# A change to a kernel

A Trainium2 kernel in raw Bass. Each change is traced through the code before it is run; then its result is given, and at the end why.

## The inputs

From the reference program:

~~~python
kernel_name = 'mk_conv_seq_d4_conv_nhwc768_r2_fec910'
~~~

The reference program's inputs, by name, type and shape:

~~~text
x: float32 [2, 64, 64, 384]
L0_conv_w1: float32 [2, 8, 48, 48]
L0_conv_b1: float32 [2, 8, 48]
L0_conv_w2: float32 [2, 8, 48, 48]
L0_conv_b2: float32 [2, 8, 48]
L1_conv_w1: float32 [2, 8, 48, 48]
L1_conv_b1: float32 [2, 8, 48]
L1_conv_w2: float32 [2, 8, 48, 48]
L1_conv_b2: float32 [2, 8, 48]
L2_conv_w1: float32 [8, 48, 48, 2]
L2_conv_b1: float32 [8, 48, 2]
L2_conv_w2: float32 [8, 48, 48, 2]
L2_conv_b2: float32 [8, 48, 2]
L3_conv_w1: float32 [2, 8, 48, 48]
L3_conv_b1: float32 [2, 8, 48]
L3_conv_w2: float32 [2, 8, 48, 48]
L3_conv_b2: float32 [2, 8, 48]
~~~

## The kernel

This version passes the check below. Parts that the changes do not touch are left out, as marked.

~~~python
import numpy as np
B, H, W, C = 2, 64, 64, 384
NB = 8
BS = C // NB
P = 128
NT = C // P
HP = H // 2
KW = W // 2 + 1
Q = 64
TOK = H * W
MODES = KW * H
BANK = 512
UNIT = 2 * BANK
UNITS = 4
HALF = 64
ROWS = HALF + BS
PAIRS = NB // 2
LAMBDA = 0.01
GROUPS = [7, 7, 7, 6, 6]
PASS_GROUPS = len(GROUPS)
PASSES = 2 * B
PASS_C = C // 2
PASS_PAIRS = PAIRS // 2
PASS_STEPS = PASS_GROUPS * PASS_PAIRS
PASS_ROWS = PASS_PAIRS * ROWS
STEPS = 2 * PASS_STEPS
ALL_STEPS = B * STEPS
ALL_GROUPS = PASSES * PASS_GROUPS
STEP_COLS = 2 * H * max(GROUPS)
ITEMS = 2 * PASS_GROUPS
X_PARTS = 4
X_HP = HP // X_PARTS
S1_UNITS = 2 * X_PARTS
FLIP_UNITS = 4
FLIP_HP = HP // FLIP_UNITS
FOLD = C // 2
FOLD_ROWS = FOLD // 2
Y_SLOTS = 3
STAGE_SLOTS, BM_SLOTS, D_SLOTS, TURN_SLOTS, AN_SLOTS = 3, 3, 2, 2, 2
# ... lines 40 to 42 left out
OUT_SLOTS = 4
PREP_OPERANDS, PREP_STEPS = 10, 18
PREP_ROUND = 10
A_ROUNDS, C_ROUNDS = ALL_STEPS + 6, ALL_STEPS + L3_LAG + 3
def step_of(s):
    m = s % STEPS
    q = m % PASS_STEPS // PASS_PAIRS
    return q, m // PASS_STEPS * PASS_PAIRS + m % PASS_PAIRS, sum(GROUPS[:q]), GROUPS[q]
def step_at(i, q, g):
    return i * STEPS + g // PASS_PAIRS * PASS_STEPS + q * PASS_PAIRS + g % PASS_PAIRS
def group_of(e):
    q = e % PASS_GROUPS
    return e // PASS_GROUPS, q, sum(GROUPS[:q]), GROUPS[q]
def columns_of(e):
    _, q, k0, nk = group_of(e)
    return (0, nk - 1) if q == 0 else (k0 - 1, k0 + nk - 1)
def bank_columns(e, part, half):
    c0, c1 = columns_of(e)
    lo, hi = ((0, 4), (4, c1 - c0))[part]
    mid = lo + (hi - lo + 1) // 2
    return ((lo, mid), (mid, hi))[half]
# ... lines 64 to 72 stand in the diff
        if r < ALL_STEPS:
            o += [("S2", r)]
        if 0 <= r - 4 < ALL_STEPS:
            o += [("TA", r - 4)]
        for p in range(1, PASSES):
            if 0 <= r - first_transform_round(p) < X_PARTS:
                o += [("S1", p, 2 * (r - first_transform_round(p)))]
        for p in range(PASSES - 1):
            if 0 <= r - flip_round(p) < FLIP_UNITS:
                o += [("6A", p, 0, r - flip_round(p))]
        if 0 <= r - 1 < ALL_STEPS:
            o += [("S3", r - 1)]
        if 0 <= r - 6 < 2 * ALL_GROUPS:
            o += [("5A", (r - 6) // 2, (r - 6) % 2)]
        if 0 <= r - 2 < ALL_STEPS:
            o += [("S4", r - 2)]
        for p in range(1, PASSES):
            if 0 <= r - first_transform_round(p) < X_PARTS:
                o += [("S1", p, 2 * (r - first_transform_round(p)) + 1)]
        for p in range(PASSES - 1):
            if 0 <= r - flip_round(p) < FLIP_UNITS:
                o += [("6A", p, 1, r - flip_round(p))]
        if r == PREP_ROUND:
            o += [("PR",)]
# ... lines 97 to 104 stand in the diff
            if 2 <= z + 1 < ITEMS:
                o += [("CF", z + 1, 0)]
            o += [("H2", z, 0)]
        if z >= 2:
            o += [("CI", z - 2, 0)]
        if z < ITEMS:
            o += [("H1", z, 2), ("H1", z, 3)]
            if 2 <= z + 1 < ITEMS:
                o += [("CF", z + 1, 1)]
        if z >= 2:
            o += [("CI", z - 2, 1)]
        if z < ITEMS:
            o += [("H2", z, 1)]
    for r in range(C_ROUNDS):
        if r < ALL_STEPS:
            o += [("3L2", r)]
        if 0 <= r - L3_LAG - 3 < 2 * ALL_GROUPS:
            o += [("5C", (r - L3_LAG - 3) // 2, (r - L3_LAG - 3) % 2)]
        if 0 <= r - L3_LAG < ALL_STEPS:
            o += [("3L3", r - L3_LAG)]
        if r < ALL_STEPS:
            o += [("4L2", r)]
        for p in range(PASSES - 1):
            if 0 <= r - last_inverse_round(p) < S1_UNITS:
                o += [("6C", p, r - last_inverse_round(p))]
        if 0 <= r - L3_LAG < ALL_STEPS:
            o += [("4L3", r - L3_LAG)]
        if 0 <= r - L3_LAG - 1 < ALL_STEPS:
            o += [("TC", r - L3_LAG - 1)]
    o += [("6C", PASSES - 2, v) for v in range(C_ROUNDS - last_inverse_round(PASSES - 2), S1_UNITS)]
    o += [("6C", PASSES - 1, v) for v in range(S1_UNITS)]
    return o
class Plan:
    VECTOR = {"PR", "TA"}
    SCALAR = {"S2", "S3", "H1", "3L2", "3L3", "TC"}
# ... lines 140 to 150 left out
def constants():
# ... lines 152 to 169 left out
    h = np.array([HP * j + X_HP // 2 * x + m for x in range(2 * X_PARTS) for j in range(2) for m in range(X_HP // 2)])
    none = np.zeros_like(re)
    def by_part(re, im):
        return np.stack([re[h].reshape(2 * X_PARTS, -1, 2 * H), im[h].reshape(2 * X_PARTS, -1, 2 * H)], 1).reshape(P, 2 * H)
# ... lines 174 to 176 left out
    for s in (sh, -sh):
        zr, zi = np.concatenate([ch, -s]), np.concatenate([s, ch])
        none = np.zeros_like(zr)
        inv.append([np.stack([a.reshape(P, 2, HP), b.reshape(P, 2, HP)], 2).reshape(P, P)
# ... lines 181 to 199 left out
    for m in range(2):
        for col in range(P):
            kc = BS * (2 * m + col // HALF) + col % HALF
            for part, of in enumerate((cos, sin)):
                w = 64 * of(n * kc, C)
                w[FOLD] *= 0.5
                for t in range(2):
                    rows = FOLD_ROWS + t
                    fwd_c[0:rows, t, part, m, col] = w[t * FOLD_ROWS:t * FOLD_ROWS + rows]
                if col % HALF <= BS:
                    inv_c[col, m, part] = of(n * kc, C) / (B * H * W * C / 32)
    parts = {"dft_w": dft_w, "identity": np.eye(P), "dft_h": dft_h, "inv_h": inv_h, "inv_h_flip": inv_h_flip,
             "inv_w": inv_w, "inv_w_flip": inv_w_flip}
    parts = {n: a.reshape(P, -1).astype(np.float32) for n, a in parts.items()}
    return parts, fwd_c.reshape(FOLD_ROWS + 1, -1).astype(np.float32), inv_c.reshape(P, -1).astype(np.float32)
STAGE_COLS = X_HP * PASS_ROWS
W3, W4 = 2 * PAIRS * ROWS, NB * 2 * HALF
FWD, INV, V3, V4 = 2 * 2 * 2 * P, 2 * 2 * (FOLD + 1), 2 * PAIRS * ROWS, NB * HALF
def build(nc, x, consts, fwd_c_dram, inv_c_dram, conv_w3, conv_w4, conv_bias, l1_w3, l1_bias, l1_q, l1_e, l1_t,
# ... lines 219 to 227 left out
    with ctx:
        def sb(name, n):
            return ctx.enter_context(nc.sbuf_tensor(name, [P, n], F32))
        def sem(name):
            return ctx.enter_context(nc.semaphore(name))
        def dram(name, shape):
            return nc.dram_tensor(name, shape, F32, kind="Internal").ap()
        spectrum = dram("spectrum", (B, C + 1, KW, 2, H))
        flipped = dram("flipped", (B, C, MODES))
        update = dram("update", (B, 2, FOLD + 1, MODES))
        rows_along_w = dram("rows_along_w", (PASSES, P, HP, PASS_ROWS))
        rows_along_h = dram("rows_along_h", (2 * PASSES, 4, HP, HP, PASS_C))
        first_mix = dram("first_mix", (P, V3))
        second_mix = dram("second_mix", (ROWS, V4))
        X_AT, STAGE_AT = 0, X_PARTS * X_HP * PASS_C
        BM_AT, BM_COLS = STAGE_AT + STAGE_SLOTS * STAGE_COLS, max(GROUPS) * PASS_ROWS
        TURN_COLS = max(GROUPS) * PASS_C
        G_COLS = HP * PASS_C
# ... lines 246 to 248 left out
        RG = sb("RG", 2 * G_COLS)
# ... lines 250 to 263 left out
        def X(k):
            at = X_AT + k * X_HP * PASS_C
            return RX[:, at:at + X_HP * PASS_C]
        def stage(p, k):
            at = STAGE_AT + (p * X_PARTS + k) % STAGE_SLOTS * STAGE_COLS
            return RX[:, at:at + STAGE_COLS]
        def Bm(e):
            at = BM_AT + e % BM_SLOTS * BM_COLS
            lo, hi = columns_of(e)
            return RX[:, at:at + (hi - lo) * PASS_ROWS].rearrange("p (k r) -> p k r", r=PASS_ROWS)
        def D(e):
            at = e % D_SLOTS * TURN_COLS
            return RD[:, at:at + GROUPS[e % PASS_GROUPS] * PASS_C].rearrange("p (k c) -> p k c", c=PASS_C)
        def turned(e):
            at = (D_SLOTS + e % TURN_SLOTS) * TURN_COLS
            lo, hi = columns_of(e)
# ... lines 280 to 301 left out
        OUT_COLS = X_HP * PASS_C
        def out_slot(p, k):
            at = (p * X_PARTS + k) % OUT_SLOTS * OUT_COLS
# ... lines 305 to 312 left out
        def y(m, side):
            n = 2 * 2 * H * GROUPS[m // 2]
            at = m % Y_SLOTS * 4 * STEP_COLS + side * n
# ... lines 316 to 330 left out
        assert Y_SLOTS * 4 * STEP_COLS <= BM_AT and b_at + 2 * PAIRS * N + 2 * N <= BM_AT + BM_SLOTS * BM_COLS
# ... lines 332 to 352 left out
        prep, prep_at, at = {}, {}, 0
        for name, n in (("va0", NB // 2 * BS), ("va1", NB // 2 * BS), ("vn0", NB // 2 * BS), ("vn1", NB // 2 * BS),
                        ("vas", NB // 2 * BS), ("vad", NB // 2 * BS), ("vns", NB // 2 * BS), ("vnd", NB // 2 * BS),
                        ("v", V3), ("q0", NB * ROWS), ("q1", NB * ROWS), ("q", NB * ROWS),
                        ("e0", NB * BS), ("e1", NB * BS), ("d", NB * BS), ("e", NB * BS),
                        ("t0", NB * BS), ("t1", NB * BS), ("w4", V4)):
            prep[name] = RG[:, at:at + n]
            prep_at[name] = at
            at += n
        assert at <= 2 * G_COLS
        psum = ctx.enter_context(nc.psum_tensor("psum", [P, UNITS * UNIT], F32))
        def unit(key):
            at = plan.unit[key] % UNITS * UNIT
            return psum[:, at:at + UNIT]
        def banks(key):
            return unit(key).rearrange("p (a n) -> p a n", a=2)
        filled = sem("filled")
        vec_emptied = sem("vec_emptied")
        act_emptied = sem("act_emptied")
        dft_w_loaded = sem("dft_w_loaded")
        consts_loaded = sem("consts_loaded")
        lambda_set = sem("lambda_set")
# ... lines 375 to 380 stand in the diff
        prep_loaded = sem("prep_loaded")
        prep_zeroed = sem("prep_zeroed")
        prep_step = sem("prep_step")
        prep_stored = sem("prep_stored")
        conv_loaded = [sem(f"conv_loaded{n}") for n in range(3)]
        conv_signed = sem("conv_signed")
        fwd_loaded = sem("fwd_loaded")
        mix_loaded = sem("mix_loaded")
        folded = sem("folded")
        updated = sem("updated")
        modes_stored = [sem(f"modes_stored{s}") for s in range(A_SLOTS)]
        flipped_stored = [sem(f"flipped_stored{s}") for s in range(AN_SLOTS)]
        zero_stored = sem("zero_stored")
        zero_set = sem("zero_set")
        y_loaded = [sem(f"y_loaded{s}") for s in range(Y_SLOTS)]
        y_summed = sem("y_summed")
        y_joined = sem("y_joined")
        an_loaded = [[sem(f"an_loaded{b}{half}") for half in range(2)] for b in range(2)]
        s_folded = sem("s_folded")
        s_joined = sem("s_joined")
        result_stored = [sem(f"result_stored{b}") for b in range(B)]
        modes_loaded = [sem(f"modes_loaded{s}") for s in range(C_SLOTS)]
        update_loaded = [sem(f"update_loaded{s}") for s in range(R_SLOTS)]
        out_stored = [sem(f"out_stored{s}") for s in range(OUT_SLOTS)]
        def wait_filled(eng, key):
            eng.wait_ge(filled, plan.unit[key] + 1)
        def wait_emptied(eng, key):
            if key in plan.vec:
                eng.wait_ge(vec_emptied, plan.vec[key])
            if key in plan.act:
                eng.wait_ge(act_emptied, plan.act[key])
        def wait_modes_stored(eng, s):
            eng.wait_ge(modes_stored[s % A_SLOTS], 32 * (s // A_SLOTS + 1))
        def wait_last_modes_stored(eng):
            for s in range(ALL_STEPS - A_SLOTS, ALL_STEPS):
# ... lines 416 to 428 stand in the diff
        def spectrum_rows(b):
            c0 = b * BS + (b >= NB // 2)
            return slice(c0, c0 + BS)
        def updates_a(s):
            return s + 1
        def c_updates():
            counts, k = {}, ALL_STEPS
            for r in range(ALL_STEPS + L3_LAG):
                if r == 0:
                    for s in (0, 1):
                        k += 1
                        counts["J", s] = k
                if r + 2 < ALL_STEPS:
                    k += 1
                    counts["J", r + 2] = k
                if r < ALL_STEPS:
                    k += 1
                    counts["L2", r] = k
                if r >= L3_LAG:
                    k += 1
                    counts["L3", r - L3_LAG] = k
            return counts
        c_count = c_updates()
        def wait_updated_c(eng, *key):
# ... lines 453 to 458 stand in the diff
            first, n_first = const_at["dft_w"]
            assert first == 0
# ... lines 461 to 478 stand in the diff
            def store_turned(e):
                lo, hi = columns_of(e)
                for x in range(4):
                    sp.dma_start(rows_along_h[group_of(e)[0], x, lo:hi].rearrange("k h c -> h k c"),
                                 turned(e)[x * HP:(x + 1) * HP]).then_inc(turned_stored[e % TURN_SLOTS], 16)
            def wait_g_free(p):
                if p == 0:
                    sp.wait_ge(prep_stored, 32)
                elif p in (2, 3):
                    wait_filled(sp, ("6A", p - 2, PASS_PAIRS - 1, FLIP_UNITS - 1))
                elif p in (4, 5):
                    wait_filled(sp, ("CI", ITEMS - 1, 1))
                elif p in (6, 7):
                    wait_filled(sp, ("6C", p - 6, S1_UNITS - 1))
            def load_g(p):
                wait_g_free(p)
                wait_turned_stored(sp, PASS_GROUPS * (p + 1) - 2)
                wait_turned_stored(sp, PASS_GROUPS * (p + 1) - 1)
# ... lines 497 to 508 stand in the diff
            for k in range(X_PARTS):
                load_x(0, k)
            sp.dma_start(const[:, n_first:], consts[:, n_first:]).then_inc(consts_loaded, 16)
            sp.dma_start(RW[:, 0:W3], conv_w3[0]).then_inc(conv_loaded[0], 16)
            sp.dma_start(RW[0:ROWS, W3:W3 + W4], conv_w4[0]).then_inc(conv_loaded[0], 16)
            sp.dma_start(RW[0:ROWS, W3 + W4:], conv_bias[0]).then_inc(conv_loaded[0], 16)
            sp.dma_start(l1_bias_sb, l1_bias).then_inc(conv_loaded[0], 16)
            def load_prep(name, src):
                parts, n_rows, cols = src.shape
                dst = RG[0:n_rows, prep_at[name]:prep_at[name] + parts * cols]
                sp.dma_start(dst.rearrange("p (a c) -> p a c", c=cols), src.rearrange("a p c -> p a c")
                             ).then_inc(prep_loaded, 16)
            def load_y(m):
                q, i = m // 2, m % 2
                if m >= Y_SLOTS:
                    sp.wait_ge(y_joined, 2 * B * ((m - Y_SLOTS) // 2 + 1))
                for g in range(PAIRS):
                    wait_modes_stored(sp, step_at(i, q, g))
                nk, k0 = GROUPS[q], sum(GROUPS[:q])
                loaded = y_loaded[m % Y_SLOTS]
                for side in range(2):
                    src = spectrum[i, side * FOLD:(side + 1) * FOLD, k0:k0 + nk].rearrange("(t p) k a h -> p t (k a h)", t=2)
                    dst = y(m, side)[0:FOLD_ROWS].rearrange("p t k a h -> p t (k a h)")
                    sp.dma_start(dst, src).then_inc(loaded, 16)
                n = nk * 2 * H
                last = spectrum[i, C:C + 1, k0:k0 + nk].rearrange("c k a h -> c (k a h)")
                at = m % Y_SLOTS * 4 * STEP_COLS
                for part in range(4):
                    sp.dma_start(RX[FOLD_ROWS:FOLD_ROWS + 1, at + part * n:at + (part + 1) * n], last).then_inc(loaded, 16)
            def load_an(z):
                q, b = z // 2, z % 2
                n0, n = sum(GROUPS[:q]) * H, GROUPS[q] * H
                src = flipped[b].rearrange("(g s c) n -> s c g n", s=2, c=BS)
                for half in range(2):
                    g = slice(half * PASS_PAIRS, (half + 1) * PASS_PAIRS)
                    for s in range(2):
                        sp.dma_start(an[b][s * HALF:s * HALF + BS, g, 0:n], src[s, :, g, n0:n0 + n]
                                     ).then_inc(an_loaded[b][half], 16)
            def load_conv(n):
                a = conv_at[n]
                sp.dma_start(a[:, 0:W3], conv_w3[n]).then_inc(conv_loaded[n], 16)
# ... lines 550 to 556 stand in the diff
                load_x(1, k)
            load_prep("q0", l1_q)
            load_prep("e0", l1_e)
            load_prep("t0", l1_t)
# ... lines 561 to 590 stand in the diff
                    sp.dma_start(v4[0:ROWS], second_mix).then_inc(mix_loaded, 16)
                    sp.dma_start(inv_c, inv_c_dram).then_inc(mix_loaded, 16)
# ... lines 593 to 602 stand in the diff
            load_an(1)
            load_conv(2)
            for z in range(ITEMS - 2):
                wait_filled(sp, ("H1", z, PAIRS - 1))
                load_an(z + 2)
                if z + 4 < ITEMS:
                    load_y(z + 4)
            def load_step(s):
                q, g, k0, nk = step_of(s)
                i = s // STEPS
                if s >= C_SLOTS:
                    wait_filled(sp, ("TC", s - C_SLOTS))
                dst = modes_c(s).rearrange("p (k a h) -> p k a h", a=2, h=H)
                for b in range(2):
                    sp.dma_start(dst[b * HALF:b * HALF + BS], spectrum[i, spectrum_rows(2 * g + b), k0:k0 + nk]
                                 ).then_inc(modes_loaded[s % C_SLOTS], 16)
                if s >= R_SLOTS:
                    wait_updated_c(sp, "J", s - R_SLOTS)
                sp.wait_ge(result_stored[i], 48 * (q + 1))
                dst = update_c(s).rearrange("p (a n) -> p a n", a=2)
                n0, cols = k0 * H, nk * H
                for b in range(2):
                    upper = g // 2
                    c0 = (2 * g + b) * BS - upper * (FOLD - 1)
                    rows = slice(b * HALF, b * HALF + BS)
                    for a in range(2):
                        sp.dma_start(dst[rows, a], update[i, a ^ upper, c0:c0 + BS, n0:n0 + cols]
                                     ).then_inc(update_loaded[s % R_SLOTS], 16)
            sp.wait_ge(y_joined, 2 * ITEMS)
            for r in range(-5, C_ROUNDS):
                if r + 5 < ALL_STEPS:
                    load_step(r + 5)
                e = (r - L3_LAG - 4) // 2
                if r % 2 == 0 and 0 <= e < ALL_GROUPS:
                    for part in range(2):
                        wait_emptied(sp, ("5C", e, part))
                    store_turned(ALL_GROUPS + e)
# ... lines 640 to 646 stand in the diff
        def _(pool):
            def store_an(p, g):
                wait_emptied(pool, ("6A", p, g, FLIP_UNITS - 1))
                c0 = p % 2 * PASS_C + g * (PASS_C // 2)
                pool.dma_start(flipped[p // 2, c0:c0 + PASS_C // 2], AN(p, g)
                               ).then_inc(flipped_stored[(p * PASS_PAIRS + g) % AN_SLOTS], 16)
            for m in range(STAGE_SLOTS):
                at = STAGE_AT + m * STAGE_COLS
                pad = RX[:, at:at + STAGE_COLS].rearrange("p (m r) -> p m r", r=ROWS)[:, :, BS:HALF]
                nc.gpsimd.memset(pad, 0.0).then_inc(pads_zeroed, 1)
            zeros = RN[0:KW, 0:2 * H]
            nc.gpsimd.memset(zeros, 0.0).then_inc(zero_set, 1)
# ... lines 659 to 664 stand in the diff
                s = r - 3
                if 0 <= s < ALL_STEPS:
                    i, (q, g, k0, nk) = s // STEPS, step_of(s)
                    stored = modes_stored[s % A_SLOTS]
                    src = modes_a(s).rearrange("p (k a h) -> p k a h", a=2, h=H)
                    pool.wait_ge(updated, updates_a(s))
                    for b in range(2):
                        pool.dma_start(spectrum[i, spectrum_rows(2 * g + b), k0:k0 + nk], src[b * HALF:b * HALF + BS]
                                       ).then_inc(stored, 16)
                if r == PREP_ROUND + 1:
                    pool.wait_ge(prep_step, PREP_STEPS)
                    pool.dma_start(first_mix, prep["v"]).then_inc(prep_stored, 16)
                    pool.dma_start(second_mix, prep["w4"][0:ROWS]).then_inc(prep_stored, 16)
                for p in range(PASSES - 1):
                    if r == flip_round(p) + FLIP_UNITS:
                        for g in range(PASS_PAIRS):
                            store_an(p, g)
            for g in range(PASS_PAIRS):
                store_an(PASSES - 1, g)
            for z in range(ITEMS):
                q, b = z // 2, z % 2
                n0, n = sum(GROUPS[:q]) * H, GROUPS[q] * H
                for t in range(2):
                    wait_emptied(pool, ("CI", z, t))
                for sign in range(2):
                    dst = update[b, sign, 0:FOLD, n0:n0 + n].rearrange("(t p) n -> p t n", t=2)
                    pool.dma_start(dst, result[b][0:FOLD_ROWS, :, sign, 0:n]).then_inc(result_stored[b], 16)
                last = update[b, :, FOLD:FOLD + 1, n0:n0 + n].rearrange("s c n -> c s n")
                pool.dma_start(last, result[b][FOLD_ROWS:FOLD_ROWS + 1, 1, :, 0:n]).then_inc(result_stored[b], 16)
            for p in range(PASSES):
                for k in range(X_PARTS):
                    wait_emptied(pool, ("6C", p, 2 * k))
                    wait_emptied(pool, ("6C", p, 2 * k + 1))
                    pool.dma_start(out[p, k], out_slot(p, k)).then_inc(out_stored[(p * X_PARTS + k) % OUT_SLOTS], 16)
            for s in range(OUT_SLOTS):
                pool.wait_ge(out_stored[s], 16 * (PASSES * X_PARTS // OUT_SLOTS))
        @block.tensor
        def _(pe):
# ... lines 703 to 707 left out
            def s1(p, v):
                key, k = ("S1", p, v), v // 2
# ... lines 710 to 713 left out
                for to in range(2):
                    at = (to * X_HP // 2 + v % 2 * 2) * PASS_C
# ... lines 716 to 741 left out
            def mix_first(key, layer, n, src):
# ... lines 743 to 745 left out
                for a in range(2):
                    for b in range(2):
                        rows = slice(b * HALF, b * HALF + BS)
                        dst = bank[0:ROWS, b * BANK:b * BANK + nk * H].rearrange("p (k h) -> p k h", h=H)
                        mm = nc.tensor.matmul(dst, w3[layer][rows, a, g], src[rows, :, a], start=a == 0, stop=a == 1)
# ... lines 751 to 762 left out
            def turn(key, n, src):
# ... lines 764 to 769 left out
            def s5(key, matrix, stage, first):
                _, e, part = key
                if part == 0:
# ... lines 773 to 775 left out
                for half in range(2):
                    lo, hi = bank_columns(e, part, half)
                    dst = bank[:, half * BANK:half * BANK + (hi - lo) * PASS_C].rearrange("p (k c) -> p k c", c=PASS_C)
                    d = D(first + e)
                    if e % PASS_GROUPS == 0 and lo == 0:
                        nc.tensor.matmul(dst[:, 0], matrix[:, P:2 * P], d[:, 0], start=True, stop=False)
                        nc.tensor.matmul(dst[:, 0], matrix[:, 2 * P:3 * P], d[:, 1], start=False, stop=True)
                        mm = nc.tensor.matmul(dst[:, 1:], matrix[:, 0:P], d[:, 2:hi + 1], start=True, stop=True)
                    else:
                        at = lo + (e % PASS_GROUPS == 0)
                        mm = nc.tensor.matmul(dst, matrix[:, 0:P], d[:, at:at + hi - lo], start=True, stop=True)
# ... lines 787 to 798 left out
            def s6c(key):
                _, p, v = key
                if v == 0:
                    pe.wait_ge(g_loaded[p % 2], g_uses(PASSES + p))
                bank = take(key)
                n, k = 2 * PASS_C, v // 2
                for to in range(2):
                    h = k * X_HP + to * X_HP // 2 + v % 2 * 2
                    for j in range(2):
                        rows = slice(j * HALF, (j + 1) * HALF)
                        dst = bank[to * HALF:(to + 1) * HALF, j * BANK:j * BANK + n].rearrange("p (h c) -> p h c", c=PASS_C)
                        mm = nc.tensor.matmul(dst, inv_w[rows], G(p)[rows, h:h + 2], start=True, stop=True)
                mm.then_inc(filled, 1)
            def cf(z, m):
# ... lines 813 to 816 left out
                for part in range(2):
                    for t in range(2):
                        rows = slice(0, FOLD_ROWS + t)
                        mm = nc.tensor.matmul(bank[:, part * BANK:part * BANK + n], fwd_c_view[rows, t, part, m],
                                              uv[d][rows, part, t, 0:n], start=t == 0, stop=t == 1)
                mm.then_inc(filled, 1)
            def h1(z, g):
                key, q, b = ("H1", z, g), z // 2, z % 2
# ... lines 825 to 837 left out
            def h2(z, h):
                key, q = ("H2", z, h), z // 2
                n = GROUPS[q] * H
                wait_emptied(pe, ("H1", z, 2 * h + 1))
# ... lines 842 to 848 left out
            def ci(z, h):
# ... lines 850 to 854 left out
                for part in range(2):
                    for g in range(2):
                        mm = nc.tensor.matmul(bank[0:FOLD_ROWS + h, part * BANK:part * BANK + n],
                                              inv_c_view[:, g, part, cols], s_sum[b][:, part, g, 0:n],
# ... lines 859 to 861 left out
            for key in plan.order:
                stage = key[0]
                if stage == "S1":
# ... lines 865 to 878 left out
                elif stage == "TA":
                    _, s = key
                    pe.wait_ge(updated, updates_a(s))
                    turn(key, s, modes_a(s))
                elif stage == "5A":
                    s5(key, cst("inv_h_flip"), "TA", 0)
                elif stage == "6A":
# ... lines 886 to 890 left out
                elif stage == "H1":
                    h1(*key[1:])
                elif stage == "H2":
# ... lines 894 to 912 left out
                elif stage == "TC":
                    _, s = key
                    wait_updated_c(pe, "L3", s)
                    turn(key, s, modes_c(s))
                elif stage == "5C":
                    s5(key, cst("inv_h"), "TC", ALL_GROUPS)
                elif stage == "6C":
                    s6c(key)
        def s1_views(key, j):
            _, p, v = key
            n = 2 * PASS_ROWS
            at = j * (STAGE_COLS // 2) + v % 2 * n
            dst = stage(p, v // 2)[:, at:at + n].rearrange("p (m r) -> p m r", r=ROWS)
            dst = bass.AP(dst.tensor, dst.offset, [list(dst.ap[0]), [ROWS, n // ROWS], [HALF, 2], [1, BS]])
            return dst, banks(key)[:, j, 0:2 * PASS_C].rearrange("p (m b c) -> p m b c", b=2, c=BS)
        def turn_views(key, first):
# ... lines 929 to 932 left out
            dst = D(first + s // PASS_PAIRS)[:, :, c0:c0 + 2 * BS].rearrange("p k (b c) -> p k b c", b=2)
            return dst, src
        def s5_views(key, half, first):
            _, e, part = key
            lo, hi = bank_columns(e, part, half)
            src = banks(key)[:, half, 0:(hi - lo) * PASS_C].rearrange("p (k c) -> p k c", c=PASS_C)
            return turned(first + e)[:, lo:hi], src
        def s6a_views(key, half):
# ... lines 941 to 943 left out
            dst = AN(p, g).rearrange("p (w j h) -> p h j w", j=2, h=HP)[:, h0:h0 + n]
            return dst, banks(key)[0:PASS_C // 2, half, 0:n * 2 * KW].rearrange("p (h j w) -> p h j w", j=2, w=KW)
# ... lines 946 to 950 left out
        def o_views(key, n, slot):
            nk = step_of(n)[3]
            dst = shrunk(slot, nk)[0:ROWS].rearrange("p (a n) -> p a n", a=2)
            return dst, banks(key)[0:ROWS, :, 0:nk * H]
        def wait_stage_free(eng, key):
            _, p, v = key
            if p == 0 and v == 0:
                eng.wait_ge(pads_zeroed, STAGE_SLOTS)
            m = p * X_PARTS + v // 2 - STAGE_SLOTS
            if v % 2 == 0 and m >= 0:
                wait_stage_stored(eng, m // X_PARTS, m % X_PARTS)
        def wait_turn_free(eng, e):
            if e >= TURN_SLOTS:
                wait_turned_stored(eng, e - TURN_SLOTS)
        def wait_an_free(eng, key):
            _, p, g, v = key
            if p == 0 and v == 0:
                eng.wait_ge(zero_stored, 16 * B)
            if p > 0 and v == 0:
                wait_flipped_stored(eng, p - 1, g)
        def wait_out_free(eng, key):
            _, p, v = key
            if p == 0 and v == 0:
                for b in range(B):
                    eng.wait_ge(result_stored[b], 48 * PASS_GROUPS)
            m = p * X_PARTS + v // 2 - OUT_SLOTS
            if v % 2 == 0 and m >= 0:
                eng.wait_ge(out_stored[m % OUT_SLOTS], 16 * (m // OUT_SLOTS + 1))
        @block.scalar
        def _(act):
            def copy(dst, src):
                return nc.scalar.activation(dst, src, ACT.Copy)
# ... lines 983 to 991 left out
            def above(key, n, slot):
                dst, src = o_views(key, n, slot)
                wait_filled(act, key)
                nc.scalar.activation(dst, src, ACT.Relu, bias=minus_lambda_l0 if key[0] == "S4" else minus_lambda
                                     ).then_inc(act_emptied, 1)
            act.wait_ge(lambda_set, 2)
            for key in plan.order:
# ... lines 999 to 1001 left out
                if stage == "S1":
# ... lines 1003 to 1022 left out
                elif stage in ("5A", "5C"):
                    at = 0 if stage == "5A" else ALL_GROUPS
# ... lines 1025 to 1027 left out
                elif stage == "6A":
# ... lines 1029 to 1038 left out
                elif stage == "H1":
# ... lines 1040 to 1046 left out
                elif stage == "H2":
                    _, z, h = key
                    n = GROUPS[z // 2] * H
                    dst = shrunk(h, GROUPS[z // 2]).rearrange("p (a n) -> p a n", a=2)
                    if z > 0:
                        act.wait_ge(vec_emptied, plan.vec["H2", z - 1, h])
                    wait_filled(act, key)
                    nc.scalar.activation(dst, banks(key)[:, :, 0:n], ACT.Relu, bias=minus_lambda_l1
                                         ).then_inc(act_emptied, 1)
                elif stage == "CI":
# ... lines 1057 to 1061 left out
                    elif h == 0:
                        for g in range(PASS_PAIRS):
                            wait_flipped_stored(act, PASSES - 1, g)
# ... lines 1065 to 1080 left out
                elif stage == "TC":
                    _, s = key
                    e = s // PASS_PAIRS
                    if s == 0:
                        for b in range(B):
                            act.wait_ge(result_stored[b], 48 * PASS_GROUPS)
# ... lines 1087 to 1089 left out
                    copy(*turn_views(key, ALL_GROUPS)).then_inc(act_emptied, 1)
# ... lines 1091 to 1095 left out
        def _(vec):
            def copy(dst, src):
                return nc.vector.tensor_copy(dst, src)
# ... lines 1099 to 1111 left out
            def add_to(modes, s, src, edges, edge_scale):
# ... lines 1113 to 1119 left out
                last = nc.vector.tensor_tensor(m[:, :, k], m[:, :, k], src[:, :, k], ALU.add)
                if edges:
                    vec.wait_ge(folded, folds_done)
                    for a in range(2):
                        z = folds[0:ROWS, a * edges * H:(a + 1) * edges * H].rearrange("p (k h) -> p k h", h=H)
                        last = nc.vector.scalar_tensor_tensor(out=m[:, a, 0:edges], in0=z, scalar=edge_scale,
# ... lines 1126 to 1129 left out
                last.then_inc(updated, 1)
            def shrink(key, n, slot):
                dst, src = o_views(key, n, slot)
                vec.wait_ge(act_emptied, plan.act[key])
                nc.vector.scalar_tensor_tensor(out=dst, in0=src, scalar=LAMBDA / 64 if key[0] == "S4" else LAMBDA, in1=dst, op0=ALU.add, op1=ALU.min
# ... lines 1135 to 1167 left out
            def halve_v():
# ... lines 1169 to 1171 left out
                for s, lo, part in ((0, 0, vas), (0, HALF, vad), (1, 0, vnd), (1, HALF, vns)):
                    step(nc.vector.tensor_scalar(v[:, s, :, lo:lo + BS], part, 0.5, None, ALU.mult))
# ... lines 1174 to 1189 left out
            def sign(layer):
                vec.wait_ge(conv_loaded[layer], 64 if layer == 0 else 48)
                part = w3[layer][:, 1, :, 0:BS]
                nc.vector.tensor_scalar(part, part, -1.0, None, ALU.mult).then_inc(conv_signed, 1)
# ... lines 1194 to 1197 left out
                part = w4[layer][HALF:ROWS, :, :, 0]
                nc.vector.tensor_scalar(part, part, -1.0, None, ALU.mult).then_inc(conv_signed, 1)
            def sum_sides(m):
                vec.wait_ge(y_loaded[m % Y_SLOTS], 96 * (m // Y_SLOTS + 1))
# ... lines 1202 to 1208 left out
            def join_images(z):
                q, d = z // 2, z % 2
                vec.wait_ge(y_summed, 8 * (q + 1))
                for f in range(2):
                    dst = uv[d][0:FOLD_ROWS + 1, f, :, 0:GROUPS[q] * H].rearrange("p t (k h) -> p t k h", h=H)
                    nc.vector.tensor_tensor(dst, plane(2 * q, 1, f), plane(2 * q + 1, 1, f), (ALU.add, ALU.subtract)[d]
                                            ).then_inc(y_joined, 1)
            def fold_s(z):
                vec.wait_ge(vec_emptied, plan.vec["H2", z, 1])
# ... lines 1218 to 1221 left out
            def join_s(q):
                vec.wait_ge(s_folded, 2 * B * (q + 1))
# ... lines 1224 to 1230 left out
            for key in plan.order:
# ... lines 1232 to 1234 left out
                if stage == "S1":
# ... lines 1236 to 1238 left out
                    if key == ("S1", 0, S1_UNITS - 1):
# ... lines 1240 to 1242 left out
                elif stage == "S4":
                    _, s = key
                    shrink(key, s, s % 2)
                    vec.wait_ge(vec_emptied, plan.vec[key])
                    add_to(modes_a(s), s, shrunk(s % 2, step_of(s)[3]), edges_of(s), 0.5)
                    if s == 2:
                        prepare_q()
                    elif s == 3:
                        prepare_e()
                    elif s == 4:
                        halve_q()
                    elif s == 5:
                        finish_e()
                    elif s == 6:
                        halve_v()
                    elif s == 7:
                        halve_t()
                elif stage == "TA":
                    _, s = key
                    e = s // PASS_PAIRS
                    if e >= D_SLOTS:
# ... lines 1264 to 1273 stand in the diff
                        join_images(0)
                    elif s == ALL_STEPS - 1:
                        join_images(1)
                elif stage in ("5A", "5C"):
                    at = 0 if stage == "5A" else ALL_GROUPS
                    wait_turn_free(vec, at + key[1])
                    wait_filled(vec, key)
                    copy(*s5_views(key, 1, at)).then_inc(vec_emptied, 1)
                elif stage == "6A":
                    wait_an_free(vec, key)
                    wait_filled(vec, key)
                    copy(*s6a_views(key, 1)).then_inc(vec_emptied, 1)
                    if key == ("6A", PASSES - 1, 0, 1):
                        sum_sides(2)
                        sum_planes(2)
                    elif key == ("6A", PASSES - 1, 1, 1):
                        sum_sides(3)
                        sum_planes(3)
                    elif key == ("6A", PASSES - 1, 1, 3):
                        join_images(2)
                elif stage == "CF":
# ... lines 1295 to 1301 left out
                    if h == 0 and 1 < z < ITEMS - 1:
                        if z % 2 == 0:
                            join_images(z + 1)
                        elif z + 2 < ITEMS:
                            sum_sides(z + 2)
                elif stage == "H2":
# ... lines 1308 to 1325 left out
                    if z > 0 and h == 0 and z + 3 < ITEMS:
# ... lines 1327 to 1332 left out
                elif stage == "CI":
# ... lines 1334 to 1339 left out
                    if z == 0 and h == 0:
                        for e in (ALL_GROUPS - 2, ALL_GROUPS - 1):
# ... lines 1342 to 1347 left out
                    if h == 0 and z % 2 == 0 and z + 4 < ITEMS:
                        join_images(z + 4)
                    elif h == 0 and z % 2 == 1 and z + 5 < ITEMS:
                        sum_planes(z + 5)
                elif stage == "4L2":
# ... lines 1353 to 1357 left out
                    if s + 2 < ALL_STEPS:
# ... lines 1359 to 1373 left out
    at = places().reshape(NB, BS)
# ... lines 1375 to 1418 left out
def kernel(x, **weights):
# ... lines 1420 to 1428 left out
    parts, fwd_c, inv_c = constants()
    const_at, at = {}, 0
    for name, a in parts.items():
        const_at[name] = (at, a.shape[1])
        at += a.shape[1]
    arrays = {
        "x": np.asarray(x)[..., places()].reshape(B, 2, X_PARTS, X_HP, W, 2, PASS_C).transpose(0, 5, 2, 1, 4, 3, 6)
        .reshape(PASSES, X_PARTS, P, X_HP * PASS_C),
        "consts": np.concatenate(list(parts.values()), 1),
# ... lines 1438 to 1451 left out
    out = nc.dram_tensor("out", (PASSES, X_PARTS, P, X_HP * PASS_C), mybir.dt.float32, kind="ExternalOutput").ap()
    build(nc, *ins, out, const_at)
    r = run_bass_kernel_spmd(nc, [arrays], core_ids=[0])
    y = r.results[0]["out"].reshape(B, 2, X_PARTS, 2, W, 2, X_HP // 2, PASS_C)
    y = y.transpose(0, 5, 2, 3, 6, 4, 1, 7).reshape(B, H, W, C)
# ... lines 1457 to 1459 left out
~~~

## The check

Each version is built for the chip and then run in the instruction-level simulator with its race detector on. The run must end, and the outputs must be finite and agree with the reference within bounds. A version can fail by a data race, a semaphore race, a deadlock, NaN or inf, wrong values, a read of memory that it has not written, or a refusal by the build. The simulator fills memory that was never written with NaN and refuses most reads of bytes that still belong to an earlier tile.

## Change 1, to the kernel above

~~~diff
--- before.py
+++ after.py
@@ -64,9 +64,9 @@
 def first_transform_round(p):
     return 3 if p == 1 else 10 * p - 8
 def flip_round(p):
-    return 10 * p + 18
+    return 10 * p + (18 if p == PASSES - 2 else 19)
 def last_inverse_round(p):
-    return 10 * p + (16 if p < PASSES - 2 else 18)
+    return 10 * p + (16 if p < PASSES - 2 else 21)
 def order():
     o = [("S1", 0, v) for v in range(S1_UNITS)]
     for r in range(A_ROUNDS):
@@ -97,8 +97,10 @@
         if 0 <= r - ALL_STEPS - 4 < 2:
             o += [("CF", 0, r - ALL_STEPS - 4)]
     o += [("CF", 1, h) for h in range(2)]
+    for h in range(2):
+        o += [("H1", 0, 2 * h), ("H1", 0, 2 * h + 1), ("H2", 0, h)]
     o += [("6A", PASSES - 1, g, v) for g in range(PASS_PAIRS) for v in range(FLIP_UNITS)]
-    for z in range(ITEMS + 2):
+    for z in range(1, ITEMS + 2):
         if z < ITEMS:
             o += [("H1", z, 0), ("H1", z, 1)]
         if z < ITEMS:
@@ -375,6 +377,7 @@
         pads_zeroed = sem("pads_zeroed")
         x_loaded = [sem(f"x_loaded{k}") for k in range(X_PARTS)]
         stage_stored = [sem(f"stage_stored{s}") for s in range(STAGE_SLOTS)]
+        first_stage_stored = [sem(f"first_stage_stored{k}") for k in range(X_PARTS)]
         bm_loaded = [sem(f"bm_loaded{s}") for s in range(BM_SLOTS)]
         turned_stored = [sem(f"turned_stored{s}") for s in range(TURN_SLOTS)]
         g_loaded = [sem(f"g_loaded{s}") for s in range(2)]
@@ -416,13 +419,16 @@
                 wait_modes_stored(eng, s)
         def wait_stage_stored(eng, p, k):
             m = p * X_PARTS + k
-            eng.wait_ge(stage_stored[m % STAGE_SLOTS], 64 * (m // STAGE_SLOTS + 1))
+            halves = sum(n % STAGE_SLOTS == m % STAGE_SLOTS for n in range(min(m + 1, X_PARTS)))
+            eng.wait_ge(stage_stored[m % STAGE_SLOTS], 64 * (m // STAGE_SLOTS + 1) - 32 * halves)
+            if p == 0:
+                eng.wait_ge(first_stage_stored[k], 32)
         def wait_bm_loaded(eng, e):
             eng.wait_ge(bm_loaded[e % BM_SLOTS], 16 * (e // BM_SLOTS + 1))
         def wait_turned_stored(eng, e):
             eng.wait_ge(turned_stored[e % TURN_SLOTS], 64 * (e // TURN_SLOTS + 1))
         def g_uses(p):
-            return sum(16 * (8 if m % PASSES == PASSES - 1 else 1) for m in range(p % 2, p + 1, 2))
+            return sum(16 * (8 if m == 2 * PASSES - 1 else 1) for m in range(p % 2, p + 1, 2))
         def wait_flipped_stored(eng, p, g):
             m = p * PASS_PAIRS + g
             eng.wait_ge(flipped_stored[m % AN_SLOTS], 16 * (m // AN_SLOTS + 1))
@@ -453,6 +459,10 @@
             eng.wait_ge(updated, c_count[key])
         def edges_of(s):
             return 2 if step_of(s)[0] == 0 else 0
+        def stage_views(p, k, x):
+            at = (4 * k + x) * X_HP
+            return (rows_along_w[p, at:at + X_HP].rearrange("y q r -> q y r"),
+                    stage(p, k)[x * HP:(x + 1) * HP].rearrange("q (y r) -> q y r", r=PASS_ROWS))
         block = ctx.enter_context(nc.Block())
         @block.sync
         def _(sp):
@@ -461,18 +471,16 @@
             sp.dma_start(const[:, 0:n_first], consts[:, 0:n_first]).then_inc(dft_w_loaded, 16)
             def load_x(p, k):
                 sp.dma_start(X(k), x[p, k]).then_inc(x_loaded[k], 16)
-            def store_stage(p, k):
+            def store_stage(p, k, parts):
                 wait_emptied(sp, ("S1", p, 2 * k))
                 wait_emptied(sp, ("S1", p, 2 * k + 1))
-                for x in range(4):
-                    at = (4 * k + x) * X_HP
-                    sp.dma_start(rows_along_w[p, at:at + X_HP].rearrange("y q r -> q y r"),
-                                 stage(p, k)[x * HP:(x + 1) * HP].rearrange("q (y r) -> q y r", r=PASS_ROWS)
-                                 ).then_inc(stage_stored[(p * X_PARTS + k) % STAGE_SLOTS], 16)
+                for x in range(parts):
+                    dst, src = stage_views(p, k, x)
+                    sp.dma_start(dst, src).then_inc(stage_stored[(p * X_PARTS + k) % STAGE_SLOTS], 16)
             def load_bm(e):
                 p, q, _, _ = group_of(e)
                 if q == 0:
-                    for k in range(1, X_PARTS):
+                    for k in range(X_PARTS):
                         wait_stage_stored(sp, p, k)
                 lo, hi = columns_of(e)
                 sp.dma_start(Bm(e), rows_along_w[p, :, lo:hi]).then_inc(bm_loaded[e % BM_SLOTS], 16)
@@ -497,12 +505,12 @@
                 src = rows_along_h[p].rearrange("x k h c -> (x k) h c")
                 sp.dma_start(G(p), src).then_inc(g_loaded[p % 2], 16)
             def load_g_part(p, last):
-                e = PASS_GROUPS * (p + 1) - 2 + last
+                e = PASS_GROUPS * (p + 1) - (2 if last else 4)
                 if not last:
                     wait_g_free(p)
-                    wait_turned_stored(sp, e - 1)
-                wait_turned_stored(sp, e)
-                split = columns_of(PASS_GROUPS * (p + 1) - 1)[0]
+                for turn in (e, e + 1):
+                    wait_turned_stored(sp, turn)
+                split = columns_of(PASS_GROUPS * (p + 1) - 2)[0]
                 lo, hi = (split, HP) if last else (0, split)
                 for x in range(4):
                     sp.dma_start(G(p)[x * HP + lo:x * HP + hi], rows_along_h[p, x, lo:hi]).then_inc(g_loaded[p % 2], 16)
@@ -550,7 +558,7 @@
                 sp.dma_start(a[0:ROWS, W3:W3 + W4], conv_w4[n]).then_inc(conv_loaded[n], 16)
                 sp.dma_start(a[0:ROWS, W3 + W4:], conv_bias[n]).then_inc(conv_loaded[n], 16)
             for k in range(X_PARTS):
-                store_stage(0, k)
+                store_stage(0, k, 2)
             for e in range(BM_SLOTS):
                 load_bm(e)
             for k in range(X_PARTS):
@@ -561,30 +569,30 @@
             load_prep("va0", l1_w3)
             sp.dma_start(fwd_c, fwd_c_dram).then_inc(fwd_loaded, 16)
             for r in range(A_ROUNDS):
+                if r % 2 == 1 and 0 <= (r - 7) // 2 < ALL_GROUPS:
+                    e = (r - 7) // 2
+                    for part in range(2):
+                        wait_emptied(sp, ("5A", e, part))
+                    store_turned(e)
                 for p in range(1, PASSES):
                     k = r - first_transform_round(p)
                     if 0 <= k < X_PARTS:
-                        store_stage(p, k)
+                        store_stage(p, k, 4)
                         if p + 1 < PASSES:
                             load_x(p + 1, k)
                 e = (r + 4) // 2
                 if r % 2 == 0 and BM_SLOTS <= e < ALL_GROUPS:
                     wait_filled(sp, ("S2", 2 * (e - BM_SLOTS) + 1))
                     load_bm(e)
-                if r % 2 == 1 and 0 <= (r - 7) // 2 < ALL_GROUPS:
-                    e = (r - 7) // 2
-                    for part in range(2):
-                        wait_emptied(sp, ("5A", e, part))
-                    store_turned(e)
-                for p in range(PASSES):
-                    if p < PASSES - 1 and r == 10 * p + 16:
+                for p in range(PASSES - 1):
+                    if r == 10 * p + 16:
                         load_g(p)
-                    elif p == PASSES - 1 and r == 10 * p + 14:
-                        load_g_part(p, 0)
-                if r == 37:
+                if r == 36:
                     sp.wait_ge(zero_stored, 16 * B)
-                    for m in range(Y_SLOTS):
+                    for m in range(B):
                         load_y(m)
+                if r == 38:
+                    load_y(B)
                 if r == 41:
                     wait_filled(sp, ("6A", 2, PASS_PAIRS - 1, FLIP_UNITS - 1))
                     sp.dma_start(v3, first_mix).then_inc(mix_loaded, 16)
@@ -593,10 +601,10 @@
                     for g in range(PASS_PAIRS):
                         wait_flipped_stored(sp, 1, g)
                     load_an(0)
+            load_g(PASSES - 1)
+            load_y(3)
             wait_filled(sp, ("S4", ALL_STEPS - 1))
             load_conv(1)
-            load_g_part(PASSES - 1, 1)
-            load_y(3)
             wait_filled(sp, ("6A", PASSES - 1, PASS_PAIRS - 1, FLIP_UNITS - 1))
             for g in range(PASS_PAIRS):
                 wait_flipped_stored(sp, PASSES - 1, g)
@@ -640,7 +648,7 @@
                 for p in range(PASSES):
                     if p < PASSES - 1 and r == 10 * p + 15:
                         load_g(PASSES + p)
-                    elif p == PASSES - 1 and r == 10 * p + 13:
+                    elif p == PASSES - 1 and r == 10 * p + 11:
                         load_g_part(PASSES + p, 0)
             load_g_part(2 * PASSES - 1, 1)
         @block.gpsimd
@@ -659,6 +667,12 @@
             pool.wait_ge(zero_set, 1)
             for i in range(B):
                 pool.dma_start(spectrum[i, FOLD].rearrange("k a h -> k (a h)"), zeros).then_inc(zero_stored, 16)
+            for k in range(X_PARTS):
+                wait_emptied(pool, ("S1", 0, 2 * k))
+                wait_emptied(pool, ("S1", 0, 2 * k + 1))
+                for x in range(2, 4):
+                    dst, src = stage_views(0, k, x)
+                    pool.dma_start(dst, src).then_inc(first_stage_stored[k], 16)
             nc.gpsimd.memset(prep["w4"][0:ROWS], 0.0).then_inc(prep_zeroed, 1)
             nc.gpsimd.memset(prep["v"], 0.0).then_inc(prep_zeroed, 1)
             for r in range(A_ROUNDS):
@@ -1264,10 +1278,10 @@
                         wait_filled(vec, ("5A", e - D_SLOTS, 1))
                     wait_filled(vec, key)
                     copy(*turn_views(key, 0)).then_inc(vec_emptied, 1)
-                    if s == ALL_STEPS - 6:
+                    if s == ALL_STEPS - 5:
                         sum_sides(0)
                         sum_planes(0)
-                    elif s == ALL_STEPS - 5:
+                    elif s == ALL_STEPS - 4:
                         sum_sides(1)
                         sum_planes(1)
                     elif s == ALL_STEPS - 2:
~~~

### Trace

1. The diff, in order.
- `flip_round`: 19, 29, 38 for p=0,1,2. `last_inverse_round(2)`: 38 becomes 41.
- `order`: H1 and H2 of item 0 move before the last pass's 6A; the loop starts at z=1.
- `first_stage_stored[k]`: four new semaphores. `wait_stage_stored` subtracts `32 * halves` and, for p=0, waits 32 on the new one.
- `g_uses`: only m=7 counts eight DMAs.
- `stage_views`, and `store_stage(p, k, parts)`: pass 0 stores x=0,1 on sync; the pool queue stores x=2,3.
- `load_bm` waits for k=0..3. `load_g_part` waits and split change.
- Sync loop: `store_turned` moves first in the round; `load_y(0)`, `load_y(1)` go at r=36 and `load_y(2)` at 38; `load_g(3)` and `load_y(3)` come right after the loop.
- `load_g_part(7, 0)` is at r=41. Vector `sum_sides(0)`, `sum_sides(1)` run at TA 35 and 36.

2. Sizes: ALL_STEPS=40, ALL_GROUPS=20, PASSES=4, A_ROUNDS=46, ITEMS=10. Stage slots are `m % 3`, m=4p+k.

3. Do the stage counts agree? Pass 0 adds 32 per part on `stage_stored`. Slot 0 takes m=0 (32), m=3 (64 in total), m=6 (128). The formula gives m=0: 64-32=32; m=3: 128-64=64; m=6: 192-64=128. Slot 1: m=1 is 32, m=4 is 128-32=96, the actual total. Slot 2: m=2 is 32, m=5 is 96. All match. `first_stage_stored[k]` receives two increments of 16, and the wait is 32.

4. Can a stage slot be rewritten while the pool queue still reads it? `wait_stage_free` at v even waits `wait_stage_stored(m // 4, m % 4)` with m reduced by 3. For m=0..3 that is p=0, which now includes the pool half. `load_bm(0)` waits for k=0 too; without that, x=2,3 of part 0 would be unordered with the read of `rows_along_w`. Both are closed by the added `if p == 0` and `range(X_PARTS)`.

5. Could the pool's place in its queue lock S1? S1(0,6) waits for the pool store of part 0, which waits only for S1(0,0) and S1(0,1). These need `pads_zeroed`, issued earlier on the pool. The prep memsets now come later, but nothing in the S1 prologue as printed waits for them. The partitions are 64..127 of `stage`, written by S1 evacuations already waited for through `wait_emptied`.

6. For p≥1 the additional k=0 wait, for instance m=12 at value 320-64=256: m=15 shares slot 0, and its evacuation at S1(3,6) already waited for m=12. So the later increments are causally after the full count, and a different increment cannot meet the wait. The Trainium skill's DMA page warns of two DMAs in flight sharing one semaphore; here each wait asks for the full sum of everything in flight up to it.

7. G loads. `load_g(3)` adds 16, so `g_uses(3)` = 16+16 = 32. `g_uses(7)` = 16·(1+1+1+8) = 176, from `load_g` of 1, 3, 5 and two `load_g_part` calls of four DMAs. `load_g(3)` waits for turned 18 and 19; `store_turned(19)` is at r=45, the last round. Its `wait_g_free(3)` needs 6A(1,1,3), now in round 32. It closes.

8. `load_g_part(7, 0)`: e=36, waits for 36 and 37; split is `columns_of(38)[0]` = 21-1 = 20. Columns 0..19 come from groups 35 (0..5), 36 (6..12), 37 (13..19). Group 35 shares slot 1 with 37, so the cumulative wait 64·19 covers it. The last call waits for 38 and 39 and loads 20..31. The coverage is complete.

9. Is group 37 stored by sync before r=41? The store of e=17 happens at even r with `(r - L3_LAG - 4) // 2` = 17. L3_LAG is not printed, but the passing code bounds it: `load_g(4)` at r=15 needs e=4 stored first. With lag 3 that store lands at r=16, behind it on the same queue, so the lag is at most 2. With lag 2, e=17 is at r=40; with lag 1, also 40. The r=41 wait follows the store. `wait_g_free(7)` needs 6C(1,7), round 33.

10. 6C of pass 2 from round 41: C_ROUNDS is 43+lag, and the tail `range(C_ROUNDS - 41, 8)` supplies the remaining units, for lag 2 v=4..7. Its G load is at r=35, before them. Each unit appears once.

11. `load_y` early. Slot width is 4·896=3584 columns; the slots span 0..10751, over X (0..6143) and the stage slots (6144..11519), below BM_AT=11520. Are X and the stages of pass 3 finished at r=36? `load_bm(15)` at r=26 waited on sync for all four stage stores, whose own waits imply S1 emptied and hence X read. So the writes are ordered.

12. Data for `load_y(1)`: steps 20, 21, 30, 31; step 31 is stored by the pool at its r=34. Does sync waiting there hold back PE round 33? S2(33) needs Bm(16), loaded at r=28; 5A(13) needs turned 11, stored at r=29. Neither lies behind r=36. `load_y(2)` takes steps 2, 3, 12, 13. `sum_sides(0)` at TA 35 (round 39) waits for 96 = six DMAs issued at r=36. No cycle appears.

13. `load_y(3)` right after the loop waits `y_joined` ≥ 4: joins 0 and 1 at TA 38 and 39, rounds 42 and 43. These precede H1(0) on every engine. Slot 0 is then fully read. `load_conv(1)` keeps its S4 wait.

14. The pool's `store_an` rounds become 23, 33, 42, all below 46. 6A(1) at 29 needs the first and 6A(2) at 38 the second; each pool round waits only for earlier steps.

15. Item 0 moved ahead of 6A(3). Its `an[0]` is image 0, passes 0 and 1, loaded at r=41 after `wait_flipped_stored(sp, 1, g)`; the mix weights load in the same round, and CF(0) precedes it. `load_an(2)` still waits for H1(0,3). Unit and emptied counts are keyed by the plan. The relative order of H1(0), H2(0), H1(1) is kept.

16. Did H1 or H2 rely on 6A(3) for buffer freedom (turned stored, through `g_loaded`)? Their destination regions are left out, apart from `shrunk(h, ...)`, previously used by S4. CI keeps explicit waits for turned 18, 19 and for `wait_flipped_stored(act, PASSES - 1, g)`, and CI stays after 6A(3). Nothing printed shows an overlap.

17. `store_turned` placed first: 5A(e,1) is in the same order round and needs turned e-2, stored two rounds earlier. S1 units ahead of it need stage stores of earlier rounds, already issued. No cycle.

18. No fault follows from the printed lines. The riskiest new access is the pool's reading of pass 0 stage rows, closed by `eng.wait_ge(first_stage_stored[k], 32)`; the unseen remainder is H1/H2 buffer placement. The forecast is that it passes.

Verdict before the run: it passes the check (chance of passing: 80 in 100).

### Result

The version passed the check. It also gave the right result on a Trainium2 chip.

## Why change 1 passed

A near version deadlocked:

~~~text
DeadlockException: Deadlock detected!
simulate(): machine quiescent with 37 timeline(s) still parked — deadlock:
  core 0 I-1196: parked on SemWait { wait: SyncWait { sync_type: semaphore, id: 136, ant_name: Some("updated"), wait_mode: sem_ge_imm, wait_value: Some(9), wait_reg: None }, receive_overhead_ns: 8 }
  core 0 I-142: parked on SemWait { wait: SyncWait { sync_type: semaphore, id: 112, ant_name: Some("stage_stored1"), wait_mode: sem_ge_imm, wait_value: Some(160), wait_reg: None }, receive_overhead_ns: 0 }
[cut]
~~~

From that version to this one:

~~~diff
--- before.py
+++ after.py
@@ -570,8 +570,4 @@
             sp.dma_start(fwd_c, fwd_c_dram).then_inc(fwd_loaded, 16)
             for r in range(A_ROUNDS):
-                e = (r + 4) // 2
-                if r % 2 == 0 and BM_SLOTS <= e < ALL_GROUPS:
-                    wait_filled(sp, ("S2", 2 * (e - BM_SLOTS) + 1))
-                    load_bm(e)
                 if r % 2 == 1 and 0 <= (r - 7) // 2 < ALL_GROUPS:
                     e = (r - 7) // 2
@@ -585,4 +581,8 @@
                         if p + 1 < PASSES:
                             load_x(p + 1, k)
+                e = (r + 4) // 2
+                if r % 2 == 0 and BM_SLOTS <= e < ALL_GROUPS:
+                    wait_filled(sp, ("S2", 2 * (e - BM_SLOTS) + 1))
+                    load_bm(e)
                 for p in range(PASSES - 1):
                     if r == 10 * p + 16:
~~~

The order of the sync loop was the fragile place. In the first group of each pass, `load_bm` waits on every stage part of that pass. For pass 1 that group is e=5, taken at r=6 by `e = (r + 4) // 2`. The last part, `store_stage(1, 3, 4)`, also falls at r=6, since `first_transform_round(1)` is 3. This version issues the store first, so the wait in `load_bm(5)` can be met. Passes 2 and 3 have a round to spare: last store at r=15 and 25, load at r=16 and 26.

The near version put the `load_bm` block at the head of the round. Its message names `stage_stored1` at 160: 64·3 − 32 for m=7, that is pass 1, part 3. The parked instruction is likely sync's wait in `load_bm(5)`, with the store that would raise the count behind it in the same queue. The wait on `updated` at 9 is step 8, likely the pool's at r=11. It follows from the first: in the order, S2(10), which needs group 5, precedes S4(8).

The deciding rule comes from the code and the message: a queue that waits for an increment of its own later instruction never moves.

The trace in hindsight. The forecast was right, but no step tested the tightest place. Step 6 covers only the count of the additional k=0 wait. Step 17 checks the moved `store_turned`, not `load_bm(5)` against `store_stage(1, 3, 4)` in round 6. Step 18 names the pool's stage reads as riskiest; the near run shows a store order that mattered.

Two steps hold a false clause, neither of which changes the forecast. Step 17 says that turned e-2 is stored two rounds earlier: `store_turned(e)` falls at r=2e+7 and `store_turned(e-2)` at r=2e+3, four rounds earlier. Step 4 says that without the k=0 wait the pool's x=2,3 of part 0 would be unordered with `load_bm(0)`: by the `wait_stage_free` rule that step 4 itself uses, S1(0,6) already waits for part 0 with its pool half, and `store_stage(0, 3, 2)`, on which `load_bm(0)` waits, comes after S1(0,6), so the order held through k=3.

Step 16 rested on left-out lines for the H1 and H2 destinations. Step 9 inferred the unprinted L3_LAG from the passing code. The pass settles, for the simulator, the early `load_y` and the moved item 0; the chip run separately gave the right result.

To carry over. When blocks of an unrolled issue loop are reordered on one queue, compute for each wait the round that issues the increment it needs; where both fall in the same round, the incrementing block must come first.
